# A change to a kernel

A Trainium2 kernel in Tile. Each change is traced through the code before it is run; then its result is given, and at the end why.

## The inputs

The reference program's inputs, by name, type and shape:

~~~text
x: float32 [8, 8, 256, 256]
L0_conv_fc0_w: float32 [4, 10, 4]
L0_conv_fc0_b: float32 [40]
L0_conv_w_w: float32 [4, 4, 10, 10]
L0_conv_w_b: float32 [4, 40]
L0_conv_sp_w1: float32 [4, 4, 10, 10, 12, 12, 2]
L0_conv_sp_w2: float32 [4, 4, 10, 10, 12, 12, 2]
L0_conv_betas: float32 [4, 4]
L0_conv_fc1_w: float32 [4, 128, 10]
L0_conv_fc1_b: float32 [512]
L0_conv_fc2_w: float32 [4, 2, 128]
L0_conv_fc2_b: float32 [8]
~~~

## The kernel

This version passes the check below. Lines that stand in the diff are not repeated here, as marked.

~~~python
# ... lines 1 to 4 stand in the diff
from concourse import mybir
from concourse.masks import make_identity
from concourse._compat import with_exitstack
F32 = mybir.dt.float32
AF = mybir.ActivationFunctionType
ALU = mybir.AluOpType
AX = mybir.AxisListType
PSUM = bass.MemoryType.PSUM
NB = 8
C = 8
HW = 256
NPIX = HW * HW
G = 4
WID = 10
NM = 12
HID = 128
EPS = 1e-5
PAD = -2.0
BIG = 3.0e38
NBLK = 3
NCH = 11
# ... lines 26 to 31 stand in the diff
    mm = nc.tensor.matmul
# ... lines 33 to 54 stand in the diff
    fw = load("fw", (128, 2, 32))
    fw8 = load("fw8", (128, 8, 32))
    eh0 = load("eh0", (128, 3, 2, 32))
    xe = load("xe", (128, 6, G, 5))
    wext = const.tile([128, G, WID, 5], F32, tag="c_wext", name="c_wext")
    nc.sync.dma_start(wext.rearrange("p g o j -> p (g o j)"), a["wext"].partition_broadcast(128))
# ... lines 61 to 67 stand in the diff
    nc.sync.dma_start(beta_a, a["beta"].partition_broadcast(128))
    bias3 = load("bias3", (128, 1))
    fc0x = load("fc0x", (128, 6))
    fc0c = load("fc0c", (128, 3))
    wbd = load("wbd", (128, WID, G))
    cz = load("cz", (32, 4, WID, G, 2))
    wt = load("wt", (128, 4, G, 32))
    w1 = load("w1", (128, NBLK, HID))
    w2 = load("w2", (128, G, 47))
    b2 = load("b2", (128, 1))
    edge = load("edge", (128, 4))
# ... lines 79 to 84 stand in the diff
        e = const.tile([128, n], F32, tag=f"{name}_e", name=f"{name}_e")
        nc.vector.tensor_scalar(e, t, -1.0, None, ALU.mult)
        nc.vector.tensor_tensor(e, e, t, ALU.max)
        nc.scalar.activation(e, e, AF.Exp, scale=-1.0)
        nc.vector.tensor_scalar(e, e, 1.0, None, ALU.add)
        nc.scalar.activation(e, e, AF.Ln)
        sp = const.tile([128, n], F32, tag=f"{name}_sp", name=f"{name}_sp")
        nc.vector.tensor_scalar(sp, t, 0.0, None, ALU.max)
        nc.vector.tensor_tensor(sp, sp, e, ALU.add)
        nc.vector.tensor_scalar(sp, sp, 1e-20, None, ALU.max)
        rs = const.tile([128, n], F32, tag=f"{name}_rs", name=f"{name}_rs")
        nc.vector.tensor_scalar(rs, sp, 1.1, None, ALU.mult)
        nc.vector.reciprocal(rs, rs)
        return sp, rs
    sp_p, rs_p = softplus(beta_p, 4, "bp")
    sp_a, rs_a = softplus(beta_a, 4 * G, "ba")
    io = const.tile([128, 4 * G], F32, tag="io", name="io")
    nc.vector.tensor_copy(io[:, 0:4], sp_a[:, 0:4])
    nc.vector.tensor_tensor(io[:, 4:12], sp_a[:, 4:12], rs_a[:, 0:8], ALU.mult)
    nc.vector.tensor_copy(io[:, 12:16], rs_a[:, 8:12])
    nc.vector.tensor_scalar(w1, w1, sp_p[:, 3:4], None, ALU.mult)
    for g in range(G):
        nc.vector.tensor_scalar(w2[:, g, :], w2[:, g, :], rs_a[:, 12 + g : 13 + g], None, ALU.mult)
    wc = const.tile([128, 32], F32, tag="wc", name="wc")
    p = ps_z("p_wc")
    for g in range(G):
        mm(p[32 * g : 32 * g + 6, 0, :32], fc0x[part(g), :], wt[part(g), 0, g, :], start=True, stop=True)
    mm(p[:3, 1, : WID * G], fc0c, wbd.rearrange("p o g -> p (o g)"), start=True, stop=True)
    nc.gpsimd.memset(wc, 0.0)
    for g in range(G):
        gs = slice(32 * g, 32 * g + 6)
        nc.vector.tensor_scalar(wc[gs, :], p[gs, 0, :32], sp_p[gs, 0:1], None, ALU.mult)
    cv = const.tile([3, WID, G], F32, tag="cv", name="cv")
    nc.vector.tensor_tensor(
        cv, p[:3, 1, : WID * G].rearrange("p (o g) -> p o g", o=WID),
        sp_a[:3, 0:4].unsqueeze(1).to_broadcast([3, WID, G]), ALU.mult,
    )
    for l in range(3):
        nc.vector.tensor_tensor(
            cz[0:1, l, :, :, 0], cz[0:1, l, :, :, 0],
            sp_a[0:1, 4 * l : 4 * l + 4].unsqueeze(1).to_broadcast([1, WID, G]), ALU.mult,
        )
    nc.vector.tensor_tensor(cz[0:1, 0, :, :, 0], cz[0:1, 0, :, :, 0], cv[0:1], ALU.add)
    nc.sync.dma_start(cz[25:26, 0, :, :, 0], cv[1:2])
    nc.sync.dma_start(cz[0:1, 0, :, :, 1], cv[2:3])
    nc.vector.tensor_tensor(
        wt, wt, io.rearrange("p (l g) -> p l g", l=4).unsqueeze(3).to_broadcast([128, 4, G, 32]), ALU.mult,
    )
    nc.vector.tensor_tensor(
        wext.rearrange("p g o j -> p g (o j)"), wext.rearrange("p g o j -> p g (o j)"),
        io[:, 0:4].unsqueeze(2).to_broadcast([128, G, 5 * WID]), ALU.mult,
    )
    def group_stats(chunks, name):
        n = len(chunks)
# ... lines 139 to 149 stand in the diff
        nc.vector.scalar_tensor_tensor(mv[:, 1:2], d, d, mv[:, 1:2], ALU.mult, ALU.add)
        q = ps_a(f"p_sv_{name}")
        mm(q[:, 0:1], grp, mv[:, 1:2], start=True, stop=True)
        nc.vector.tensor_scalar(mr[:, 1:2], q[:, 0:1], EPS, None, ALU.add)
# ... lines 154 to 188 stand in the diff
                t[:, 32 * i : 32 * (i + 1)],
# ... lines 190 to 195 stand in the diff
                term, f = n // 2, n % 2
                for q in range(4):
                    mm(p[part(q), 24 * k : 24 * k + 24], eh0[:, spectrum_table(k, term), f, :],
                       x2[:, :, f, 12 * term + 3 * q : 12 * term + 3 * q + 3],
                       start=n == 0, stop=n == 3)
        xe4 = xe.rearrange("p (s k) g j -> p s g j k", s=2)
        for k in range(2):
            nc.vector.tensor_copy(
                xe4[:, k, :, 0:2, :],
# ... lines 205 to 211 stand in the diff
            )
        nc.vector.tensor_reduce(
# ... lines 214 to 224 stand in the diff
                n = min(8, NBLK * WID - j0)
# ... lines 226 to 256 stand in the diff
            for k in range(3):
                nc.vector.tensor_tensor(
                    bt[:, part_, k].rearrange("p g i -> p i g"),
                    p[:, 120 * part_ : 120 * part_ + 120].rearrange(
# ... lines 261 to 284 stand in the diff
                )
# ... lines 286 to 291 stand in the diff
                for q in range(4):
                    mm(p[part(q), 120 * slot : 120 * slot + 120], fold[part(q), table, :],
                       f[part(q), part_of].rearrange("p k g o -> p (k g o)"), start=n == 0, stop=n == 1)
        nc.vector.tensor_copy(fz[0:32, :, :, 24:26], cz[:, l])
        for q in range(4):
            dst = fz[part(q), :, :, 6 * q : 6 * q + 6].rearrange("p o g k -> p k g o")
            src = p[part(q), :240].rearrange("p (k g o) -> p k g o", g=G, o=WID)
            if q % 2 == 0:
# ... lines 300 to 309 stand in the diff
                if l % 2 == 0:
                    mm(p[:, u, : NBLK * CS * NQ], fz[:, o + u].rearrange("p g k -> p (g k)"),
                       rowg.rearrange("p n j r -> p (n j r)"), start=True, stop=True)
                else:
                    for g in range(G):
                        for j in range(NQ):
                            mm(p[part(j), u, NBLK * CS * g : NBLK * CS * (g + 1)], fz[:, o + u, g, :],
                               rowg[:, :, j, :], start=True, stop=True)
# ... lines 318 to 324 stand in the diff
                if u == 0:
# ... lines 326 to 370 stand in the diff
                    nc.sync.dma_start(
                        h[32 * g : 32 * g + 6, c].rearrange("p f w -> p (f w)"), a["xp"][b, c, g])
# ... lines 373 to 498 stand in the diff
    rows = np.full((NBLK, NQ, NCH, 2), -1)
    for n in range(HW // 2):
        c, blk, j = n // 12, n % 12 // 4, n % 4
        rows[blk, j, c] = 16 * (n % 16) + 2 * (n // 16) + np.arange(2)
    return rows
def _tables():
    f32 = np.float32
    w, ky = np.arange(HW), np.arange(NM)
    kx = np.concatenate([np.arange(NM), np.arange(HW - NM, HW)])
    row_of = _row_of()
    real = row_of >= 0
    fw = np.zeros((HW, 32))
    fw[:, :NM] = np.cos(_angle(np.outer(w, ky)))
    fw[:, NM : 2 * NM] = -np.sin(_angle(np.outer(w, ky)))
    fw8 = np.tile(fw.reshape(8, 32, 32).transpose(1, 0, 2), (4, 1, 1))
    fw = fw.reshape(2, 128, 32).transpose(1, 0, 2)
    rows = np.zeros((3, HW, 32))
    rows[0, :, : 2 * NM] = np.cos(_angle(np.outer(w, kx)))
    rows[1, :, : 2 * NM] = np.sin(_angle(np.outer(w, kx)))
    rows[2] = -rows[1]
    eh0 = rows.reshape(3, 2, 128, 32).transpose(2, 0, 1, 3)
    eh = np.where(real[None, ..., None], rows[:, row_of], 0.0).reshape(3, NBLK, NQ, CS, 32)
    eh = eh.transpose(2, 3, 0, 1, 4)
    eh_q = np.zeros((NQ, 32, 3, NBLK, 32))
    eh_q[:, :CS] = eh
    line = np.linspace(0.0, 1.0, HW).astype(f32)
    rowg = np.zeros((4, 32) + row_of.shape)
    n = np.arange(NM + 1)
    ang = _angle(n[:, None, None, None, None] * row_of)
    rowg[:, : NM + 1] = np.where(real, np.cos(ang), 0.0)
    rowg[:, NM + 1 : 2 * NM + 1] = np.where(real, np.sin(ang), 0.0)[1:]
    rowg[0, 2 * NM + 1] = np.where(real, line[row_of], 0.0)
    fold = np.zeros((4, 32, 3, 32))
    for i in range(2 * NM):
        m, sign = (i, 1.0) if i < NM else (2 * NM - i, -1.0)
        fold[:, i, 0, m] = 1.0
        if m:
            fold[:, i, 1, NM + m], fold[:, i, 2, NM + m] = -sign, sign
    binv = np.zeros((4, 32, HW))
    c = np.where(ky == 0, 1.0, 2.0)[:, None] / NPIX
    at = 6 * (ky // 3) + ky % 3
    binv[:, at] = c * np.cos(_angle(np.outer(ky, w)))
    binv[:, at + 3] = -c * np.sin(_angle(np.outer(ky, w)))
    binv[:, 2 * NM] = 1.0
    binv[:, 2 * NM + 1] = line
    planes = [np.broadcast_to(line[:, None], (HW, HW)), np.broadcast_to(line, (HW, HW)), np.ones((HW, HW))]
    xe = np.zeros((4, 32, 2, 3, G, 5))
    for j, v in enumerate(planes):
        f = np.fft.fft2(v.astype(np.float64))[kx][:, :NM].reshape(2 * NM, 4, 3).transpose(1, 0, 2)
        xe[:, : 2 * NM, 0, :, :, 2 + j] = f.real[..., None]
        xe[:, : 2 * NM, 1, :, :, 2 + j] = f.imag[..., None]
    p = np.arange(128)
    grp = (p[:, None] // 32 == p // 32) / 32.0
    edge = np.zeros((128, 4))
    top, bottom = p % 16 == 0, p % 16 == 15
# ... lines 554 to 560 stand in the diff
    }
    return {k: np.ascontiguousarray(v, f32) for k, v in tables.items()}
def _layout(x, fc0_w, fc0_b, w_w, w_b, sp_w1, sp_w2, betas, fc1_w, fc1_b, fc2_w, fc2_b):
    z = lambda *s: np.zeros(s, np.float32)
    fc0x, fc0c, wbd, wt = z(128, 6), z(128, 3), z(128, WID, G), z(128, 4, G, 32)
    bias3, beta_p, cz = z(128, 1), z(128, 4), z(32, 4, WID, G, 2)
    w1, w2, b2 = z(128, NBLK, HID), z(HID, G, 47), z(128, 1)
    cz[0, :3, :, :, 0] = w_b[:3].reshape(3, G, WID).transpose(0, 2, 1)
    for g in range(G):
        beta_p[32 * g : 32 * g + 32] = betas[:, g]
        bias3[32 * g + 30] = 1.0
        w1[32 * g + 30] = fc1_b[HID * g : HID * (g + 1)]
        s = slice(32 * g, 32 * g + WID)
        fc0c[s, 0], fc0c[s, 1], fc0c[s, 2] = fc0_b[WID * g : WID * (g + 1)], fc0_w[g, :, 2], fc0_w[g, :, 3]
        wbd[s, :, g] = w_w[0, g].T
        for blk in range(NBLK):
            o = slice(WID * blk, WID * (blk + 1))
            s = slice(32 * g + WID * blk, 32 * g + WID * (blk + 1))
            fc0x[s, 2 * blk : 2 * blk + 2] = fc0_w[g, :, 0:2]
            bias3[s, 0] = w_b[3, WID * g : WID * (g + 1)]
            w1[s, blk] = fc1_w[g].T
            for q in range(NQ):
                wt[32 * q + WID * blk : 32 * q + WID * (blk + 1), :, g, o] = w_w[:, g].transpose(2, 0, 1)
        w2[:, g, 15], w2[:, g, 31] = fc2_w[g, 0], fc2_w[g, 1]
    b2[:, 0] = np.repeat(fc2_b, 16)
    spw = z(4, 3, 4, 32, G, 2, WID, WID)
    for n, w in enumerate((sp_w1, sp_w2)):
        v = w.reshape(4, G, WID, WID, NM, 4, 3, 2).transpose(0, 6, 5, 4, 1, 7, 3, 2)
        spw[:, :, :, NM * n : NM * (n + 1)] = v
    rows = np.where(_row_of() < 0, 0, _row_of()).transpose(2, 0, 1, 3)
    xp = x.reshape(-1, G, 2, HW, HW)[:, :, :, rows]
    xp = xp.transpose(0, 3, 1, 4, 2, 5, 6, 7)
    return {
        "x": np.ascontiguousarray(x).reshape(x.shape[0], C, NPIX),
        "xp": np.ascontiguousarray(xp).reshape(x.shape[0], NCH, G, 6, NQ * PIX),
        "fc0x": fc0x, "fc0c": fc0c, "wbd": wbd, "cz": cz, "wt": wt, "bias3": bias3,
        "beta_p": beta_p, "w1": w1, "w2": w2, "b2": b2,
        "beta": np.ascontiguousarray(betas).reshape(1, 16),
        "wext": np.concatenate([fc0_w, fc0_b.reshape(G, WID, 1)], 2).reshape(1, 200),
        "spw": spw.reshape(4, 3, 128, -1),
    }
def kernel(**inputs):
    import concourse.bacc as bacc
    from concourse.bass_utils import run_bass_kernel_spmd as run
    given = {k.replace("L0_conv_", ""): np.asarray(v) for k, v in inputs.items()}
    arrays = {f"in_{k}": np.ascontiguousarray(v) for k, v in {**_tables(), **_layout(**given)}.items()}
    n_img = given["x"].shape[0]
    nc = bacc.Bacc("TRN2", target_bir_lowering=False, num_devices=1)
    aps = {
        k[3:]: nc.dram_tensor(k, v.shape, mybir.dt.from_np(v.dtype), kind="ExternalInput").ap()
        for k, v in arrays.items()
    }
    out = nc.dram_tensor("out", (n_img, C, NPIX), F32, kind="ExternalOutput").ap()
    with tile.TileContext(nc) as tc:
        fno_dilate_kernel(tc, aps, out)
    r = run(nc, [arrays], core_ids=[0])
    return r.results[0]["out"].reshape(n_img, C, HW, HW)
~~~

## The check

Each version is built for the chip and then run in the instruction-level simulator with its race detector on. The run must end, and the outputs must be finite and agree with the reference within bounds. A version can fail by a data race, a semaphore race, a deadlock, NaN or inf, wrong values, a read of memory that it has not written, or a refusal by the build. The simulator fills memory that was never written with NaN and refuses most reads of bytes that still belong to an earlier tile. Tile gives a tile its slot at its first write; tiles of one tag take their slots in the order in which the code first writes them, while other ready work may be reordered; a deadlock over slots is found when the kernel is built.

## Change 1, to the kernel above

~~~diff
--- before.py
+++ after.py
@@ -1,4 +1,5 @@
 from contextlib import ExitStack
+from functools import partial
 import numpy as np
 import concourse.bass as bass
 import concourse.tile as tile
@@ -26,6 +27,8 @@
 NQ = 4
 CS = 2 * NCH
 PIX = 2 * HW
+DR = 2
+STEPS = 128
 @with_exitstack
 def fno_dilate_kernel(ctx: ExitStack, tc: tile.TileContext, a: dict, out: bass.AP):
     nc = tc.nc
@@ -33,22 +36,18 @@
     PE = mybir.EngineType.PE
     const = ctx.enter_context(tc.tile_pool(name="const", bufs=1))
     sb = ctx.enter_context(tc.tile_pool(name="sb", bufs=2))
-    ps = ctx.enter_context(tc.tile_pool(name="ps", bufs=4, space=PSUM))
+    ps = ctx.enter_context(tc.tile_pool(name="ps", bufs=2, space=PSUM))
+    dram = ctx.enter_context(tc.tile_pool(name="dram", bufs=2, space=bass.MemoryType.DRAM))
     def ps_z(name):
-        return ps.tile([128, 2, 512], F32, tag="z", name=name)
+        return ps.tile([128, 2, 512], F32, tag="z", bufs=3, name=name)
     def ps_a(name):
-        return ps_z(name)[:, 0, :]
+        return ps.tile([128, 512], F32, tag="a", bufs=2, name=name)
     def part(i):
         return slice(32 * i, 32 * i + 32)
     def load(name, shape):
         t = const.tile(list(shape), F32, tag=f"c_{name}", name=f"c_{name}")
         nc.sync.dma_start(t, a[name])
         return t
-    def load_x(b):
-        t = sb.tile([128, 4096], F32, tag="x", bufs=1, name=f"x_{b}")
-        nc.sync.dma_start(t, a["x"][b].rearrange("c (p f) -> (c p) f", p=16))
-        return t
-    x_tiles = {0: load_x(0)}
     ident = const.tile([128, 128], F32, tag="ident", name="ident")
     make_identity(nc, ident)
     grp = load("grp", (128, 128))
@@ -61,7 +60,7 @@
     rowg = load("rowg", (128, NBLK, NQ, CS))
     fold = load("fold", (128, 3, 32))
     binv = load("binv", (128, HW))
-    eh_f = load("eh_f", (NQ * CS, 3, NBLK, 32))
+    eh_f = load("eh_f", (CS * NQ, 3, NBLK, 32))
     eh_q = load("eh_q", (128, 3, NBLK, 32))
     beta_p = load("beta_p", (128, 4))
     beta_a = const.tile([128, 4 * G], F32, tag="c_beta_a", name="c_beta_a")
@@ -79,6 +78,13 @@
     h = const.tile([128, NCH, NQ, PIX], F32, tag="h", name="h")
     for c in range(NCH):
         nc.gpsimd.memset(h[:, c], 0.0)
+    turned = const.tile([128, 3, 2048], F32, tag="turned", name="turned")
+    yin = const.tile([128, DR + 2, HW + 2], F32, tag="yin", name="yin")
+    nc.gpsimd.memset(yin, -BIG)
+    y_rows = [dram.tile([C * HW + 2, HW], F32, tag=f"y{i}", bufs=1, name=f"y_rows{i}") for i in range(2)]
+    for t in y_rows:
+        for r in (0, C * HW + 1):
+            nc.sync.dma_start(t[r : r + 1], yin[0:1, 0, :HW])
     fz = const.tile([128, WID, G, 32], F32, tag="fz", name="fz")
     nc.gpsimd.memset(fz, 0.0)
     def softplus(t, n, name):
@@ -139,11 +145,13 @@
         st = sb.tile([128, n, 6], F32, tag="bn", name=f"bn_{name}")
         for i, c in enumerate(chunks):
             nc.vector.bn_stats(st[:, i, :], c)
+        return stats_end(st, name)
+    def stats_end(st, name):
         mv = sb.tile([128, 2], F32, tag="mv", name=f"mv_{name}")
         nc.vector.bn_aggr(mv, st.rearrange("p n s -> p (n s)"))
         p = ps_a(f"p_st_{name}")
         mm(p[:, 0:1], grp, mv[:, 0:1], start=True, stop=True)
-        mr = sb.tile([128, 2], F32, tag="mr", name=f"mr_{name}")
+        mr = sb.tile([128, 2], F32, tag="mr", bufs=4, name=f"mr_{name}")
         nc.vector.tensor_copy(mr[:, 0:1], p[:, 0:1])
         d = sb.tile([128, 1], F32, tag="d", name=f"d_{name}")
         nc.vector.tensor_tensor(d, mv[:, 0:1], mr[:, 0:1], ALU.subtract)
@@ -154,35 +162,52 @@
         nc.scalar.activation(mr[:, 1:2], mr[:, 1:2], AF.Sqrt)
         nc.vector.reciprocal(mr[:, 1:2], mr[:, 1:2])
         return mr
-    def spectrum_x(b):
-        x = x_tiles[b]
-        mr = group_stats([x[:, 512 * i : 512 * (i + 1)] for i in range(8)], f"x{b}")
-        a0 = sb.tile([128, 128, 16], F32, tag="A", bufs=1, name=f"a0_{b}")
+    late = [None]
+    def unit(burst, after):
+        burst()
+        if late[0] is not None:
+            late[0]()
+        late[0] = after
+    def spectrum_x(b, out_):
+        x = turned[:, 0:2]
+        src = a["x"][b].rearrange("c (p i f) -> (c p) i f", p=16, i=2)
+        for i in range(2):
+            nc.sync.dma_start(x[:, i], src[:, i])
+        yield 2
+        mr = group_stats([x[:, i // 4, 512 * (i % 4) : 512 * (i % 4 + 1)] for i in range(8)], f"x{b}")
+        out_["mr"] = mr
+        yield 1
+        a0 = sb.tile([128, 128, 16], F32, tag="Z", bufs=1, name=f"a0_{b}")
+        xt = turned[:, 2].rearrange("p (f r c) -> p f r c", f=2, r=8)
         for half in range(2):
-            xn = x[:, 2048 * half : 2048 * (half + 1)]
+            xn = x[:, half]
             nc.vector.tensor_scalar(xn, xn, mr[:, 0:1], mr[:, 1:2], ALU.subtract, ALU.mult)
             xn = xn.rearrange("p (r w) -> p r w", r=8)
-            xt = sb.tile([128, 2, 8, 128], F32, tag="ht", name=f"xt_{b}_{half}")
-            for r in range(0, 8, 2):
-                t = ps_a(f"p_xt_{b}_{half}_{r}")
-                for i in range(4):
+            yield 1
+            for r in range(0, 8, 4):
+                t = ps_z(f"p_xt_{b}_{half}_{r}")
+                for i in range(8):
                     nc.tensor.transpose(
-                        t[:, 128 * i : 128 * (i + 1)],
+                        t[:, i // 4, 128 * (i % 4) : 128 * (i % 4 + 1)],
                         xn[:, r + i // 2, 128 * (i % 2) : 128 * (i % 2 + 1)], ident,
                     )
-                nc.vector.tensor_copy(
-                    xt[:, :, r : r + 2, :], t.rearrange("p (r f c) -> p f r c", r=2, f=2)
-                )
+                dst = xt[:, :, r : r + 4, :].rearrange("p f (u r) c -> p u r f c", u=2)
+                src = t.rearrange("p u (r f c) -> p u r f c", r=2, f=2)
+                nc.vector.tensor_copy(dst[:, 0], src[:, 0])
+                nc.scalar.copy(dst[:, 1], src[:, 1])
+                yield 1
+            p = ps_z(f"p_a0_{b}_{half}")
             for i in range(2):
-                p = ps_a(f"p_a0_{b}_{half}_{i}")
                 for f in range(2):
-                    mm(p[:32, :], fw[:, f, :], xt[:, f, 4 * i : 4 * i + 4, :],
+                    mm(p[:32, i, :], fw[:, f, :], xt[:, f, 4 * i : 4 * i + 4, :],
                        start=f == 0, stop=f == 1)
-                r0 = 8 * half + 4 * i
-                nc.vector.tensor_copy(
-                    a0[:32, :, r0 : r0 + 4], p[:32, :].rearrange("p (r c) -> p c r", r=4)
-                )
-        x2 = sb.tile([128, C, 2, 32], F32, tag="xs", name=f"x2_{b}")
+            nc.vector.tensor_copy(
+                a0[:32, :, 8 * half : 8 * half + 8].rearrange("p c (i r) -> p i r c", i=2),
+                p[:32].rearrange("p i (r c) -> p i r c", r=4),
+            )
+            yield 1
+        yield 1
+        x2 = turned[:, 2, :512].rearrange("p (c f k) -> p c f k", c=C, f=2)
         t = ps_a(f"p_x2_{b}")
         for i in range(16):
             nc.tensor.transpose(
@@ -190,6 +215,7 @@
                 a0[:32, 8 * i : 8 * (i + 1), :].rearrange("p c r -> p (c r)"), ident[:32, :32],
             )
         nc.vector.tensor_copy(x2.rearrange("p c f k -> p (c f k)"), t)
+        yield 1
         p = ps_a(f"p_xs_{b}")
         for k in range(2):
             for n in range(4):
@@ -205,7 +231,7 @@
                 p[:, 24 * k : 24 * k + 24].rearrange("p (g j k) -> p g j k", g=G, j=2),
             )
         bt = sb.tile([128, 2, 3, G, WID], F32, tag="B", bufs=1, name=f"B_{b}_0")
-        prod = sb.tile([128, 6, G, WID, 5], F32, tag="ht", name=f"prod_{b}")
+        prod = turned[:, 0, :1200].rearrange("p (i g o j) -> p i g o j", i=6, g=G, o=WID)
         for i in range(6):
             nc.vector.tensor_tensor(
                 prod[:, i], wext, xe[:, i].unsqueeze(2).to_broadcast([128, G, WID, 5]), ALU.mult
@@ -214,11 +240,11 @@
             bt.rearrange("p s k g o -> p (s k g o)"),
             prod.rearrange("p i g o j -> p (i g o) j"), AX.X, ALU.add,
         )
-        return bt, mr
+        out_["bt"] = bt
     def spectrum_table(k, term):
         return 0 if k == term else (1 if k == 0 else 2)
-    def spectrum_h(b, l, at):
-        rows = sb.tile([128, NBLK * WID * 128], F32, tag="big", bufs=1, name=f"AT_{b}_{l}")
+    def spectrum_h(b, l, at, out_):
+        rows = turned.rearrange("p t f -> p (t f)")[:, : NBLK * WID * 128]
         if l % 2 == 1:
             view = rows.rearrange("p (i g k) -> p i g k", g=G, k=32)
             for j0 in range(0, NBLK * WID, 8):
@@ -226,31 +252,35 @@
                 t = ps_z(f"p_at_{b}_{l}_{j0}")
                 for i in range(n):
                     nc.tensor.transpose(
-                        t[: NQ * CS, i // 4, 128 * (i % 4) : 128 * (i % 4 + 1)],
-                        at[:, :, :, j0 + i], ident)
-                dst = rows[: NQ * CS, 128 * j0 : 128 * (j0 + n)]
-                src = t[: NQ * CS].rearrange("p u w -> p (u w)")[:, : 128 * n]
+                        t[: CS * NQ, i // 4, 128 * (i % 4) : 128 * (i % 4 + 1)],
+                        at[:, :CS, :, j0 + i].rearrange("p r j -> p (r j)"), ident)
+                dst = rows[: CS * NQ, 128 * j0 : 128 * (j0 + n)]
+                src = t[: CS * NQ].rearrange("p u w -> p (u w)")[:, : 128 * n]
                 if (j0 // 8) % 2 == 0:
                     nc.vector.tensor_copy(dst, src)
                 else:
                     nc.scalar.copy(dst, src)
-            eh, m = eh_f, NQ * CS
-            read = lambda blk, k0: view[:m, WID * blk : WID * (blk + 1), :, k0 : k0 + 3]
+                if j0 == 8:
+                    yield 1
+            eh, m = eh_f, CS * NQ
+            yield 1
         else:
             view = rows.rearrange("p (g i k) -> p i g k", g=G, k=32)
-            for i in range(4):
-                cut = at[:, NBLK * WID * i : NBLK * WID * (i + 1), :]
-                over = bass.AP(cut.tensor, cut.offset, [cut.ap[0], cut.ap[1], [1, 32]])
-                nc.vector.transpose(rows[:, 960 * i : 960 * (i + 1)].rearrange("p (i r) -> p i r", r=32), over)
+            for g in range(G):
+                nc.vector.transpose(
+                    rows[:, 960 * g : 960 * (g + 1)].rearrange("p (i r) -> p i r", r=32),
+                    at[:, :, g, : NBLK * WID].rearrange("p r i -> p i r"))
             eh, m = eh_q, 128
-            read = lambda blk, k0: view[:m, WID * blk : WID * (blk + 1), :, k0 : k0 + 3]
+            yield 2
         p = ps_a(f"p_b_{b}_{l}")
         for k in range(2):
             for n in range(2 * NBLK):
                 term, blk = n // NBLK, n % NBLK
                 for q in range(4):
+                    k0 = 12 * term + 3 * q
                     mm(p[part(q), 120 * k : 120 * k + 120], eh[:, spectrum_table(k, term), blk, :],
-                       read(blk, 12 * term + 3 * q), start=n == 0, stop=n == 2 * NBLK - 1)
+                       view[:m, WID * blk : WID * (blk + 1), :, k0 : k0 + 3],
+                       start=n == 0, stop=n == 2 * NBLK - 1)
         bt = sb.tile([128, 2, 3, G, WID], F32, tag="B", bufs=1, name=f"B_{b}_{l}")
         s = io[:, 4 * l : 4 * l + 4]
         for part_ in range(2):
@@ -261,24 +291,16 @@
                         "p (i g k) -> p i g k", i=WID, g=G)[:, :, :, k],
                     s.unsqueeze(1).to_broadcast([128, WID, G]), ALU.mult,
                 )
-        return bt
-    def load_sw(b, l):
-        tiles = []
-        for k in range(3):
-            t = sb.tile([128, G, 2 * WID, WID], F32, tag="xs", name=f"sw_{b}_{l}_{k}")
-            nc.sync.dma_start(t.rearrange("p g m i -> p (g m i)"), a["spw"][l, k])
-            tiles.append(t)
-        return tiles
+        out_["bt"] = bt
     def mix(b, l, bt):
         s = [sb.tile([128, 3, G, 2, WID], F32, tag=f"S{i}", bufs=1, name=f"S{i}_{b}_{l}") for i in range(2)]
-        sw = load_sw(b, l)
         for k in range(3):
+            sw = sb.tile([128, G, 2 * WID, WID], F32, tag="sw", name=f"sw_{b}_{l}_{k}")
+            nc.sync.dma_start(sw.rearrange("p g m i -> p (g m i)"), a["spw"][l, k])
             for k2 in range(2):
-                pr = sb.tile([128, G, 2 * WID, WID], F32, tag="ht", name=f"pr_{b}_{l}_{k}_{k2}")
+                pr = turned[:, 2, 1024 * k2 : 1024 * k2 + 800].rearrange("p (g m i) -> p g m i", g=G, i=WID)
                 nc.vector.tensor_tensor(
-                    pr, sw[k], bt[:, k2, k].unsqueeze(2).to_broadcast([128, G, 2 * WID, WID]),
-                    ALU.mult,
-                )
+                    pr, sw, bt[:, k2, k].unsqueeze(2).to_broadcast([128, G, 2 * WID, WID]), ALU.mult)
                 nc.vector.tensor_reduce(
                     s[k2][:, k].rearrange("p g s o -> p (g s o)"),
                     pr.rearrange("p g m i -> p (g m) i"), AX.X, ALU.add,
@@ -286,6 +308,7 @@
         f = sb.tile([128, 2, 3, G, WID], F32, tag="F", bufs=1, name=f"F_{b}_{l}")
         nc.vector.tensor_tensor(f[:, 0], s[0][:, :, :, 0, :], s[1][:, :, :, 1, :], ALU.subtract)
         nc.vector.tensor_tensor(f[:, 1], s[0][:, :, :, 1, :], s[1][:, :, :, 0, :], ALU.add)
+        yield 6
         p = ps_a(f"p_f_{b}_{l}")
         for slot in range(2):
             for n, (table, part_of) in enumerate(((0, slot), (1 + slot, 1 - slot))):
@@ -300,10 +323,12 @@
                 nc.vector.tensor_copy(dst, src)
             else:
                 nc.scalar.copy(dst, src)
-    def rows_of(b, l):
-        z = sb.tile([128, CS, NQ, 32], F32, tag="big", bufs=1, name=f"Z_{b}_{l}")
-        nc.gpsimd.memset(z[:, :, :, NBLK * WID :], 0.0)
-        zv = z[:, :, :, : NBLK * WID].rearrange("p r f (n o) -> p o n r f", n=NBLK)
+        yield 1
+    def rows_of(b, l, out_):
+        z = sb.tile([128, 32, NQ, 32], F32, tag="Z", bufs=1, name=f"Z_{b}_{l}")
+        nc.gpsimd.memset(z[:, :CS, :, NBLK * WID :], 0.0)
+        nc.gpsimd.memset(z[:, CS:], 0.0)
+        zv = z[:, :CS, :, : NBLK * WID].rearrange("p r f (n o) -> p o n r f", n=NBLK)
         for o in range(0, WID, 2):
             p = ps_z(f"p_g_{b}_{l}_{o}")
             for u in range(2):
@@ -318,7 +343,8 @@
             for u in range(2):
                 src = p[:, u, : NBLK * CS * NQ]
                 if l % 2 == 0:
-                    dst, src = zv[:, o + u].rearrange("p n r f -> p n f r"), src.rearrange("p (n f r) -> p n f r", n=NBLK, r=CS)
+                    dst = zv[:, o + u].rearrange("p n r f -> p n f r")
+                    src = src.rearrange("p (n f r) -> p n f r", n=NBLK, r=CS)
                 else:
                     dst = zv[:, o + u].rearrange("p n r f -> p f n r")
                     src = src.rearrange("p (f n r) -> p f n r", f=NQ, n=NBLK)
@@ -326,45 +352,66 @@
                     nc.vector.tensor_copy(dst, src)
                 else:
                     nc.scalar.copy(dst, src)
-        return z
-    def layer(b, l, z, mr=None):
-        at = None
-        if l == 1:
-            at = sb.tile([128, G * NBLK * WID + 1, 24], F32, tag="A", bufs=1, name=f"A_{b}_{l}")
-            nc.gpsimd.memset(at[:, :, CS:], 0.0)
-            nc.gpsimd.memset(at[:, G * NBLK * WID], 0.0)
-        elif l < 3:
-            at = sb.tile([128, NQ, CS, 32], F32, tag="A", bufs=1, name=f"A_{b}_{l}")
-        ht = {}
+            if o % 4 == 2:
+                yield 1
+        out_["z"] = z
+        yield 1
+    def layer(b, l, z, mr, stored):
         def turn(c):
-            if c % 2 == 0:
-                ht[0] = sb.tile([128, 2, NQ, 2, 8, 32], F32, tag="ht", name=f"ht_{b}_{l}_{c}")
-            nc.vector.transpose(
-                ht[0][:, c % 2].rearrange("p f s v i -> p (f s v i)"),
-                h[:, c].rearrange("p f w -> p (f w)"),
-            )
-            return (ht[0], c // 2, 2) if c % 2 == 1 else ((ht[0], c // 2, 1) if c == NCH - 1 else None)
-        def transform(t, d, n):
+            nc.vector.transpose(turned[:, c % 3], h[:, c].rearrange("p f w -> p (f w)"))
+            if c % 2 == 1:
+                return (c - 1, c)
+            return (c,) if c == NCH - 1 else None
+        def transform(chunks):
+            order = sorted(chunks, key=lambda c: c % 3)
+            n = len(order)
+            lo = order[0] % 3
+            step = order[-1] % 3 - lo if n == 2 else 1
+            t = turned[:, lo : lo + step * (n - 1) + 1 : step].rearrange(
+                "p n (f s v i) -> p n f s v i", f=NQ, s=2, v=8)
             m = 2 * n * NBLK * WID
-            pair = [ps_z(f"p_d_{b}_{l}_{d}_{i}") for i in range(2)]
+            pair = [ps_z(f"p_d_{b}_{l}_{order[0]}_{i}") for i in range(2)]
             for v in range(8):
                 for f in range(NQ):
                     for q in range(NQ):
                         mm(pair[q // 2][part(f), q % 2, :m], fw8[part(q), v, :],
-                           t[part(q), :n, f, :, v, : NBLK * WID], start=v == 0, stop=v == 7)
+                           t[part(q), :, f, :, v, : NBLK * WID], start=v == 0, stop=v == 7)
             for i in range(2):
-                src = pair[i][:, :, :m]
-                if l == 1:
-                    dst = at[:, : G * NBLK * WID].rearrange("p (q i) r -> p q i r", q=NQ)[
-                        :, 2 * i : 2 * i + 2, :, 4 * d : 4 * d + 2 * n]
-                    src = src.rearrange("p q (r i) -> p q i r", i=NBLK * WID)
+                for k, c in enumerate(order):
+                    dst = z[:, 2 * c : 2 * c + 2, 2 * i : 2 * i + 2, : NBLK * WID].rearrange("p s q i -> p q s i")
+                    src = pair[i][:, :, 60 * k : 60 * k + 60].rearrange("p q (s i) -> p q s i", s=2)
+                    if i == 0:
+                        nc.vector.tensor_copy(dst, src)
+                    else:
+                        nc.scalar.copy(dst, src)
+        def burst(c):
+            pair = [ps_z(f"p_z_{b}_{l}_{c}_{i}") for i in range(2)]
+            for f in range(NQ):
+                for q in range(NQ):
+                    o = pair[q // 2][part(f), q % 2, :]
+                    if l == 0:
+                        k = slice(32 * q, 32 * q + 6)
+                        mm(o, wc[k, :], h[k, c, f, :], start=True, stop=False)
+                    else:
+                        g = q if l % 2 == 0 else f
+                        mm(o, wt[part(q), l, g, :], h[part(q), c, f, :], start=True, stop=False)
+            for s in range(2):
+                for q in range(NQ):
+                    mm(pair[q // 2][:, q % 2, HW * s : HW * (s + 1)],
+                       z[part(q), 2 * c + s].rearrange("p f o -> p (f o)"), binv[part(q), :],
+                       start=False, stop=s == 1)
+            for i in range(2):
+                dst = h[:, c, 2 * i : 2 * i + 2, :]
+                if l < 3:
+                    nc.scalar.activation(dst, pair[i], AF.Silu)
+                elif i == 0:
+                    nc.vector.tensor_scalar(dst, pair[i], bias3, None, ALU.add)
                 else:
-                    dst = at[:, 2 * i : 2 * i + 2, 4 * d : 4 * d + 2 * n, : NBLK * WID]
-                    src = src.rearrange("p q (r i) -> p q r i", i=NBLK * WID)
-                if i == 0:
-                    nc.vector.tensor_copy(dst, src)
-                else:
-                    nc.scalar.copy(dst, src)
+                    nc.scalar.activation(dst, pair[i], AF.Identity, bias=bias3)
+            if l < 3:
+                ready.append(turn(c))
+            else:
+                nc.sync.dma_start(stored[c], h[:, c].rearrange("p f w -> p (f w)"))
         if l == 0:
             for c in range(NCH):
                 for g in range(G):
@@ -373,126 +420,134 @@
                 hc = h[:, c].rearrange("p f w -> p (f w)")
                 nc.vector.tensor_scalar(hc, hc, mr[:, 0:1], mr[:, 1:2], ALU.subtract, ALU.mult)
         ready = []
-        with tc.manual_schedule(engines={PE}):
-            for c in range(NCH):
-                pair = [ps_z(f"p_z_{b}_{l}_{c}_{i}") for i in range(2)]
-                for f in range(NQ):
-                    for q in range(NQ):
-                        o = pair[q // 2][part(f), q % 2, :]
-                        if l == 0:
-                            k = slice(32 * q, 32 * q + 6)
-                            mm(o, wc[k, :], h[k, c, f, :], start=True, stop=False)
-                        else:
-                            g = q if l % 2 == 0 else f
-                            mm(o, wt[part(q), l, g, :], h[part(q), c, f, :], start=True, stop=False)
-                for s in range(2):
-                    for q in range(NQ):
-                        mm(pair[q // 2][:, q % 2, HW * s : HW * (s + 1)],
-                           z[part(q), 2 * c + s].rearrange("p f o -> p (f o)"), binv[part(q), :], start=False, stop=s == 1)
-                for i in range(2):
-                    dst = h[:, c, 2 * i : 2 * i + 2, :]
-                    if l < 3:
-                        nc.scalar.activation(dst, pair[i], AF.Silu)
-                    elif i == 0:
-                        nc.vector.tensor_scalar(dst, pair[i], bias3, None, ALU.add)
-                    else:
-                        nc.scalar.activation(dst, pair[i], AF.Identity, bias=bias3)
-                if l < 3:
-                    ready.append(turn(c))
-                    if c >= 2 and ready[c - 2] is not None:
-                        transform(*ready[c - 2])
-            if l < 3:
-                for r in ready[-2:]:
-                    if r is not None:
-                        transform(*r)
-        return at
-    def head(b, between):
-        x1 = sb.tile([128, 18, HW + 2], F32, tag="big", bufs=1, name=f"x1_{b}")
-        nc.gpsimd.memset(x1[:, 0:1, :], -BIG)
-        nc.gpsimd.memset(x1[:, 17:18, :], -BIG)
-        nc.gpsimd.memset(x1[:, 1:17, 0:1], -BIG)
-        nc.gpsimd.memset(x1[:, 1:17, HW + 1 : HW + 2], -BIG)
-        nc.sync.dma_start(
-            x1[:, 1:17, 1 : HW + 1], a["x"][b].rearrange("c (p r w) -> (c p) r w", p=16, r=16))
-        def first(t, rb):
-            n = 16 * t + rb
+        for c in range(NCH):
+            before = ready[c - 1] if l < 3 and c > 0 else None
+            unit(partial(burst, c), partial(transform, before) if before is not None else None)
+            yield 1
+        if l < 3:
+            yield 2
+            transform(ready[NCH - 1])
+            yield 1
+    def layers(b, stored):
+        d = {}
+        yield from spectrum_x(b, d)
+        for l in range(4):
+            if l > 0:
+                yield from spectrum_h(b, l, d["z"], d)
+            yield from mix(b, l, d["bt"])
+            yield from rows_of(b, l, d)
+            yield from layer(b, l, d["z"], d["mr"], stored)
+    def load_state(b, c, stored):
+        t = sb.tile([128, NQ, PIX], F32, tag="hs", name=f"hs_{b}_{c}")
+        nc.gpsimd.dma_start(t.rearrange("p f w -> p (f w)"), stored[c])
+        return t
+    def head(b, stored, stats):
+        hs = {0: load_state(b, 0, stored)}
+        box = {}
+        def first(n):
             c, blk, j = n // 12, n % 12 // 4, n % 4
-            act = sb.tile([128, G, 512], F32, tag="ht", name=f"act_{b}_{t}_{rb}")
-            pair = [ps_z(f"p_fc1_{b}_{t}_{rb}_{i}") for i in range(2)]
+            act = sb.tile([128, G, 512], F32, tag="act", name=f"act_{b}_{n}")
+            pair = [ps_z(f"p_fc1_{b}_{n}_{i}") for i in range(2)]
             for g in range(G):
-                gs = slice(32 * g, 32 * g + 32)
-                mm(pair[g // 2][:, g % 2, :], w1[gs, blk, :], h[gs, c, j, :],
+                mm(pair[g // 2][:, g % 2, :], w1[part(g), blk, :], hs[c][part(g), j, :],
                    start=True, stop=True)
             for i in range(2):
                 nc.scalar.activation(act[:, 2 * i : 2 * i + 2, :], pair[i], AF.Silu)
-            return act
-        def second(rb, act, acc):
+            box[n] = act
+        def second(n):
+            t, rb = n // 16, n % 16
+            if rb == 0:
+                box["acc"] = ps_a(f"p_fc2_{b}_{t}")
+                box["y"] = sb.tile([128, 512], F32, tag="yp", name=f"y_{b}_{t}")
+                nc.gpsimd.dma_start(
+                    box["y"], a["x"][b].rearrange("c (p t f) -> (c p) t f", p=16, t=8)[:, t])
+            act, acc = box.pop(n), box["acc"]
             for g in range(G):
-                mm(acc[32 * g : 32 * g + 32, :], w2[:, g, 15 - rb : 47 - rb], act[:, g, :],
+                mm(acc[part(g), :], w2[:, g, 15 - rb : 47 - rb], act[:, g, :],
                    start=rb == 0, stop=rb == 15)
-        def residual(t, acc):
-            y = x1[:, 1 + 2 * t : 3 + 2 * t, 1 : HW + 1]
-            nc.vector.scalar_tensor_tensor(
-                y, acc.rearrange("p (r w) -> p r w", r=2), b2, y, ALU.add, ALU.add,
-            )
-        late = None
-        for t in range(8):
-            acc = ps_a(f"p_fc2_{b}_{t}")
-            with tc.manual_schedule(engines={PE}):
-                for rb in range(16):
-                    act = first(t, rb)
-                    if late is not None:
-                        second(*late)
-                        if late[0] == 15:
-                            residual(t - 1, late[2])
-                    late = (rb, act, acc)
-            if t == 4:
-                between()
-        second(*late)
-        residual(7, late[2])
-        return x1
-    def dilate(b, x1):
-        mr = group_stats([x1[:, 1 + r, 1 : HW + 1] for r in range(16)], f"y{b}")
-        for lo, hi in ((1, 113), (113, 128)):
-            nc.sync.dma_start(x1[lo:hi, 0, 1 : HW + 1], x1[lo - 1 : hi - 1, 16, 1 : HW + 1])
-            nc.sync.dma_start(x1[lo - 1 : hi - 1, 17, 1 : HW + 1], x1[lo:hi, 1, 1 : HW + 1])
-        nc.vector.tensor_scalar(x1[:, 0, :], x1[:, 0, :], edge[:, 0:1], None, ALU.min)
-        nc.vector.tensor_scalar(x1[:, 17, :], x1[:, 17, :], edge[:, 1:2], None, ALU.min)
-        y = out[b].rearrange("c (p f) -> (c p) f", p=16)
-        for r in range(0, 16, 4):
-            m = sb.tile([128, 6, HW], F32, tag="ht", name=f"m_{b}_{r}")
-            nc.vector.tensor_tensor(m, x1[:, r : r + 6, 0:HW], x1[:, r : r + 6, 1 : HW + 1], ALU.max)
-            nc.vector.tensor_tensor(m, m, x1[:, r : r + 6, 2 : HW + 2], ALU.max)
-            o = sb.tile([128, 4, HW], F32, tag="xs", name=f"o_{b}_{r}")
-            nc.vector.tensor_tensor(o, m[:, 0:4], m[:, 1:5], ALU.max)
-            nc.vector.tensor_tensor(o, o, m[:, 2:6], ALU.max)
+            if rb == 15:
+                y = box["y"]
+                nc.vector.scalar_tensor_tensor(y, acc, b2, y, ALU.add, ALU.add)
+                nc.vector.bn_stats(stats[:, t, :], y)
+                whole = y_rows[b % 2][:]
+                nc.gpsimd.dma_start(
+                    bass.AP(whole.tensor, whole.offset + (1 + 2 * t) * HW, [[16 * HW, 128], [1, 512]]), y)
+        for n in range(STEPS):
+            if n % 12 == 0 and n // 12 + 1 < NCH:
+                hs[n // 12 + 1] = load_state(b, n // 12 + 1, stored)
+            unit(partial(first, n), partial(second, n))
+            yield
+    def dilate(b, stats):
+        mr = stats_end(stats, f"y{b}")
+        yield
+        whole = y_rows[b % 2][:]
+        o_rows = out[b].rearrange("c (p f) -> (c p) f", p=16)
+        for r in range(0, 16, DR):
+            nc.gpsimd.dma_start(
+                yin[:, :, 1 : HW + 1],
+                bass.AP(whole.tensor, whole.offset + r * HW, [[16 * HW, 128], [HW, DR + 2], [1, HW]]))
+            yield
+            if r == 0:
+                nc.vector.tensor_scalar(yin[:, 0, :], yin[:, 0, :], edge[:, 0:1], None, ALU.min)
+            if r == 16 - DR:
+                nc.vector.tensor_scalar(yin[:, DR + 1, :], yin[:, DR + 1, :], edge[:, 1:2], None, ALU.min)
+            m = sb.tile([128, DR + 2, HW], F32, tag="m", bufs=1, name=f"m_{b}_{r}")
+            nc.vector.tensor_tensor(m, yin[:, :, 0:HW], yin[:, :, 1 : HW + 1], ALU.max)
+            nc.vector.tensor_tensor(m, m, yin[:, :, 2 : HW + 2], ALU.max)
+            o = sb.tile([128, DR, HW], F32, tag="o", name=f"o_{b}_{r}")
+            nc.vector.tensor_tensor(o, m[:, 0:DR], m[:, 1 : DR + 1], ALU.max)
+            nc.vector.tensor_tensor(o, o, m[:, 2 : DR + 2], ALU.max)
+            yield
             nc.vector.tensor_scalar(o, o, mr[:, 0:1], mr[:, 1:2], ALU.subtract, ALU.mult)
             nc.vector.tensor_scalar(o[:, :, 0:1], o[:, :, 0:1], PAD, None, ALU.max)
             nc.vector.tensor_scalar(o[:, :, HW - 1 : HW], o[:, :, HW - 1 : HW], PAD, None, ALU.max)
             if r == 0:
                 nc.vector.tensor_scalar(o[:, 0, :], o[:, 0, :], edge[:, 2:3], None, ALU.max)
-            if r == 12:
-                nc.vector.tensor_scalar(o[:, 3, :], o[:, 3, :], edge[:, 3:4], None, ALU.max)
-            nc.vector.tensor_tensor(o, o, x1[:, 1 + r : 5 + r, 1 : HW + 1], ALU.add)
-            nc.sync.dma_start(y[:, HW * r : HW * (r + 4)], o.rearrange("p r w -> p (r w)"))
-    def prologue(b):
-        bt, mr = spectrum_x(b)
-        mix(b, 0, bt)
-        return mr
+            if r == 16 - DR:
+                nc.vector.tensor_scalar(o[:, DR - 1, :], o[:, DR - 1, :], edge[:, 3:4], None, ALU.max)
+            nc.vector.tensor_tensor(o, o, yin[:, 1 : DR + 1, 1 : HW + 1], ALU.add)
+            nc.gpsimd.dma_start(o_rows[:, HW * r : HW * (r + DR)], o.rearrange("p r w -> p (r w)"))
+            yield
     n_img = a["x"].shape[0]
-    mr = {0: prologue(0)}
-    for b in range(n_img):
-        if b + 1 < n_img:
-            x_tiles[b + 1] = load_x(b + 1)
-        at_w = layer(b, 0, rows_of(b, 0), mr[b])
-        for l in range(1, 4):
-            mix(b, l, spectrum_h(b, l, at_w))
-            at_w = layer(b, l, rows_of(b, l))
-        def between():
-            if b + 1 < n_img:
-                mr[b + 1] = prologue(b + 1)
-        x1 = head(b, between)
-        dilate(b, x1)
+    heads, tails = [], []
+    def step():
+        if not heads:
+            return False
+        b, gen = heads[0]
+        if next(gen, b) is b:
+            heads.pop(0)
+            if late[0] is not None:
+                late[0]()
+                late[0] = None
+            tails.append(dilate(b, stats_of.pop(b)))
+            return step()
+        if tails and next(tails[0], 0) == 0:
+            tails.pop(0)
+        return True
+    stats_of = {}
+    share, total = 0.0, None
+    with tc.manual_schedule(engines={PE}):
+        for b in range(n_img):
+            stored = [dram.tile([128, NQ * PIX], F32, tag=f"hs{c}", name=f"stored_{b}_{c}") for c in range(NCH)]
+            count = 0
+            for n in layers(b, stored):
+                count += n
+                if total is not None:
+                    share += n * STEPS / total
+                    while share >= 1.0:
+                        share -= 1.0
+                        step()
+            total = count
+            if late[0] is not None:
+                late[0]()
+                late[0] = None
+            stats_of[b] = sb.tile([128, 8, 6], F32, tag="bn", name=f"bn_y{b}")
+            heads.append((b, head(b, stored, stats_of[b])))
+        while step():
+            pass
+        for t in tails:
+            for _ in t:
+                pass
 def _angle(n):
     return 2.0 * np.pi * (np.asarray(n, np.int64) % HW) / HW
 def _row_of():
@@ -554,7 +609,7 @@
     edge[:, 0], edge[:, 1] = np.where(top, -BIG, BIG), np.where(bottom, -BIG, BIG)
     edge[:, 2], edge[:, 3] = np.where(top, PAD, -BIG), np.where(bottom, PAD, -BIG)
     tables = {
-        "fw": fw, "fw8": fw8, "eh0": eh0, "eh_f": eh.reshape(NQ * CS, 3, NBLK, 32),
+        "fw": fw, "fw8": fw8, "eh0": eh0, "eh_f": eh.transpose(1, 0, 2, 3, 4).reshape(CS * NQ, 3, NBLK, 32),
         "eh_q": eh_q.reshape(128, 3, NBLK, 32), "rowg": rowg.reshape(128, NBLK, NQ, CS),
         "fold": fold.reshape(128, 3, 32), "binv": binv.reshape(128, HW),
         "xe": xe.reshape(128, 6, G, 5), "grp": grp, "edge": edge,
~~~

### Trace

1. Hunks in order.
   - Imports and constants: `partial`, `DR = 2`, `STEPS = 128`.
   - Pools: `ps` splits into tag `z` (3 slots) and tag `a` (2 slots); a `dram` pool appears; `load_x` goes.
   - Tables: `eh_f` is reordered to `(CS * NQ, ...)`, at the load and in `_tables`.
   - New const tiles `turned` [128,3,2048] and `yin` [128,4,258]; DRAM tiles `y_rows`.
   - `group_stats` splits off `stats_end`; `mr` gets 4 slots.
   - `late`/`unit` defer work by one burst. `spectrum_x` becomes a generator working in `turned` and tag `Z`.
   - `spectrum_h` reads `at` as [128,32,4,32] and writes rows into `turned`.
   - `mix` uses tag `sw` and `turned[:, 2]`.
   - `rows_of` allocates `z` in tag `Z`, bufs=1.
   - `layer` writes the forward transform back into `z`.
   - `head` and `dilate` become generators over DRAM state; one driver interleaves them under `manual_schedule(engines={PE})`.

2. PSUM. Tag `z` is 2 banks x 3 = 6 and tag `a` is 1 bank x 2 = 2, which is 8 banks in all, the eight the Trainium skill gives per partition in its page on PSUM.

3. SBUF in bytes per partition.
   - Const: `h` 90112, `turned` 24576, `yin` 4128, `fz` 5120. Tables and weights come to 15168 and the softplus, `io`, `wc` and `cv` tiles to 640. That is 139744.
   - `sb`: bn 384, mv 64, mr 128, d 64, Z 16384, B 960, S0+S1 1920, F 960, sw 6400, hs 16384, act 16384, yp 4096, m 4096, o 4096 = 72320.
   - The total is 212064, against about 208 KiB usable by the skill's SBUF page. It fits with about 800 bytes left.

4. Does the new `eh_f` order match its reader? `at[:, :CS, :, j0 + i]` merges r (step 128) and j (step 32) into 88 columns, r outer. The table's `eh.transpose(1, 0, 2, 3, 4)` has CS outer and NQ inner. The orders agree.

5. Even branch: are rows 22..31 of `z` written? `nc.gpsimd.memset(z[:, CS:], 0.0)` writes them before the 32-wide block transpose reads them, and columns 30 and 31 are zeroed or not read. This closes.

6. In-place use of `z`: could a transform overwrite rows a burst still needs? Burst c reads `z[part(q), 2 * c + s]`, and the transform of chunks (c-1, c) writes rows 2c-2..2c+1, after burst c in program order. No later burst reads those rows, so this closes within one layer.

7. Slots of `turned`: turn c goes to slot c % 3. Pair (0,1) uses slots 0 and 1, and (8,9) uses 2 and 0 with `order` = [9, 8], lo 0, step 2, slice 0:3:2. The shapes agree. For (10,), lo is 1 and n is 1, slice 1:2.

8. The deferral, run by hand for image 0 and l = 0. `unit` issues the burst, runs `late[0]`, then sets `late[0] = after`. In `layer`, `before = ready[c - 1]`.
   - c=0: `before` is None, burst 0 runs, `ready[0]` is None.
   - c=1: `before` is None; burst 1; `ready[1] = (0, 1)`.
   - c=2: burst 2; late is None; late becomes transform (0,1).
   - c=3: burst 3; transform (0,1) runs; `before = ready[2]` is None.
   - c=9: `before = ready[8]` is None (8 is even and not 10); burst 9; late, transform (6,7), runs; late becomes None; `ready[9] = (8, 9)`.
   - c=10: `before = ready[9] = (8, 9)`; burst 10; late is None, nothing runs; late becomes transform (8,9); `ready[10] = (10,)`.
   
   The loop then ends with transform (8,9) pending.

9. Who runs that pending work? The tail is `yield 2`, `transform(ready[NCH - 1])`, `yield 1`. It calls the transform for chunk 10 directly and does not touch `late[0]`. The driver can run it through a head's `unit`, but steps sit under `if total is not None`, and `total` is None throughout image 0; `heads` is also empty then. The flush `if late[0] is not None: late[0]()` in the driver comes only after `layers` is exhausted. So in image 0 transform (8,9) of layer 0 remains pending through `spectrum_h(0, 1)`, `mix` and `rows_of`, none of which call `unit`. It is issued in the c=0 unit of layer 1, after that layer's burst 0.

10. What follows for tag `Z`, bufs=1? Transform (8,9) holds layer 0's `z` in its closure and writes `z[:, 2 * c : 2 * c + 2, ...]` for c = 8, 9. That makes it an accessor of the old tile. The release of a tile depends on all its accessors, so the slot is free only after these copies. The new `z` of layer 1 has its first write in `rows_of`: `nc.gpsimd.memset(z[:CS...])`, in code `nc.gpsimd.memset(z[:, :CS, :, NBLK * WID :], 0.0)`, which needs the one slot.

11. Can reordering break the knot? The copies into old `z` read PSUM pairs filled by `mm(pair[q // 2]...)` of transform (8,9). These matmuls sit on PE after burst 0 of layer 1, and `tc.manual_schedule(engines={PE})` around the whole driver keeps PE in code order. Burst 0 contains `mm(..., z[part(q), 2 * c + s]..., binv...)` on the new `z`. The chain is:
    - new `z` memset needs old `z` released;
    - the release needs the (8,9) copies;
    - the copies need the (8,9) matmuls;
    - on PE these follow burst 0;
    - burst 0 needs new `z`.
    
    This is a cycle whatever the other engines do.

12. For later images the head steps can drain the pending work: 1 + 2 yielded units times 128 / `total` gives steps at the layer end. That does not help image 0, which is always built first. `spectrum_h` reading stale rows 16..19 and overwriting `turned` would also give wrong values, but the slot cycle stops the build first.

13. Remaining places, briefly. `next(gen, b) is b` works since the generators yield None. `yin` borders come from the -BIG memset, and row DMAs write only columns 1..256. For l = 3 `before` is None, so nothing is left pending there. How DRAM accesses through hand-built `bass.AP` are tracked is not settled by the printed lines and is met later anyway.

14. Weighing: the cycle of step 11 is certain on every schedule, arises in image 0 between layers 0 and 1, and is found over slots when the kernel is built. Possible stale values rank behind it. The forecast is a deadlock.

Verdict before the run: it deadlocks (chance of passing: 4 in 100).

### Result

The version deadlocked.

~~~text
DeadlockException: Deadlock detected!
Tile y_0_2_6134 (needed by I-6135, InstDMACopy from kernel.py::462) is waiting for a slot of tag 'yp' of pool 'sb' (bufs=2); all of that tag's slots are held by y_0_0_4969, y_0_1_5351.
Tile Z_0_1_1609 (needed by I-1610, InstMemset from kernel.py::329) is waiting for a slot of tag 'Z' of pool 'sb' (bufs=1); all of that tag's slots are held by Z_0_0_400.
Tile sw_0_2_2_2982 (needed by I-2983, InstDMACopy from kernel.py::299) is waiting for a slot of tag 'sw' of pool 'sb' (bufs=2); all of that tag's slots are held by sw_0_2_0_2970, sw_0_2_1_2976.
Tile p_g_0_1_6_1717 (needed by I-1718, InstMatmult from kernel.py::341) is waiting for a slot of tag 'z' of pool 'ps' (bufs=3); all of that tag's slots are held by p_g_0_1_0_1612, p_g_0_1_2_1647, p_g_0_1_4_1682.
If the tiles on a line above must be live at the same time, raise bufs= for their tag or give some of them another tag.
  line 669, in kernel: with tile.TileContext(nc) as tc:
~~~

## Trying a fix

Steps 9 to 11 found it: `Z_0_1_1609` waits for the one `Z` slot, held by `Z_0_0_400`. The `yp`, `sw` and `z` lines of the message follow from the stalled PE. Layer work must not stay in `late[0]`; the transform is issued straight after its unit's burst.

~~~diff
--- before.py
+++ after.py
@@ -423,5 +423,7 @@
         for c in range(NCH):
             before = ready[c - 1] if l < 3 and c > 0 else None
-            unit(partial(burst, c), partial(transform, before) if before is not None else None)
+            unit(partial(burst, c), None)
+            if before is not None:
+                transform(before)
             yield 1
         if l < 3:
~~~

Transform (8,9) now precedes the tail, so old `z` is released without layer 1. A fault the deadlock hid also goes: `turn(3)` overwrote slot 0 of `turned` before transform (0,1) read it; now only `turn(2)`, in slot 2, comes between. Buffers and yield counts stay the same, and `late[0]` carries only head work. The untested risk is the dependence tracking of the hand-built accesses to `y_rows`; passing is more likely than not. Chance of passing: 83 in 100.

The patched version passed the check.

The run confirms that no slot cycle remains and that outputs agree within bounds; the patched version was not run on a chip. The patch cures the fault and gives up the further delay of the pair transforms through `late[0]`; each still comes one burst after its last `turn`, and head work stays deferred.

"follow from the stalled PE" is false for `z`: its copies wait for the missing `Z` tile, so that line stalls PE. The overwrite by `turn(3)` holds in image 0's code order.

## Why change 1 failed

The deciding rule is Tile's: a slot returns only after every access to its tile. Before the change two things protected these lines: `for r in ready[-2:]` issued the last transforms before `layer` returned, and they wrote to `at`, in tag `A`, not into the tile that the bursts read.

On a chip. The build stops while the instructions are being ordered, so no program exists and nothing reaches a chip.

The trace in hindsight. The forecast before the run was right. Steps 8 to 11 decided it, and they hold. The recount agrees: 212064 bytes holds with small tiles rounded up to 32 bytes, leaving about 800.

Step 11 leaves out the PSUM link that the message adds: PE already stops in `rows_of`, before burst 0. The cycle closes there already, over the same `Z` slot.

Step 7 checks the shapes of the `turned` slices but not when they are read. By step 8's order, transform (0,1) comes after `turn(3)`, which writes the same slot as chunk 0. The patched version removes that order, and with it step 12's stale rows 16..19 in `spectrum_h`. Step 13's doubt about hand-built `bass.AP` accesses met no objection when the patched version ran, which does not show how they are tracked.

To carry over. When a change defers work by one step through a shared holder, check at each loop's end who runs the last deferred item, and whether it still touches a tile whose slot the next code on the ordered engine needs. Check too that no buffer it reads is rewritten before it runs.
